# A change to a kernel

A Trainium2 kernel in raw Bass. Each change is traced through the code before it is run; then its result is given, and at the end why.

## The inputs

From the reference program:

~~~python
kernel_name = 'mk_xattn_seq_d1_seqx_r4_0bd340'
~~~

The reference program's inputs, by name, type and shape:

~~~text
x: float32 [8, 112, 256]
ctx_1024: float32 [8, 375, 256]
L0_xattn_W_qkv: float32 [768, 256]
L0_xattn_b_qkv: float32 [768]
L0_xattn_W_o: float32 [256, 256]
L0_xattn_b_o: float32 [256]
L0_xattn_ln_gamma: float32 [256]
L0_xattn_ln_beta: float32 [256]
~~~

## The kernel

This version passes the check below. Parts that the changes do not touch are left out, as marked.

~~~python
from contextlib import ExitStack
import numpy as np
import concourse.bass as bass
from concourse import mybir
F32 = mybir.dt.float32
F32R = mybir.dt.float32r
ACT = mybir.ActivationFunctionType
ALU = mybir.AluOpType
AX_X = mybir.AxisListType.X
B, Q, KV, D, H, DK = 8, 112, 375, 256, 16, 16
EPS = 1e-5
PART = 128
EC = D // PART
NC = 3
KC = KV // NC
KVP = KV + 1
NP = H // 2
NG = H // 4
UNITS = NG * NC
GB = 4
VW = DK + 1
SIDES = 2 * DK
KROW = NP * KVP
Q_STACKS = ((0, 1), (1, 1 + GB), (1 + GB, B))
NQ = len(Q_STACKS)
HP = NP // 2
SPREAD = PART // SIDES
PRODUCTS = ((0, 0), (0, 1), (1, 0))
# ... lines 29 to 61 stand in the diff
for _n in range(B * UNITS):
    _h = MAX_HEADS[-1].stop if MAX_HEADS else EARLY_HEADS
    MAX_HEADS.append(range(_h, min(B * H, _h + (FIRST_HEADS[_n] if _n < len(FIRST_HEADS) else HEADS[_n % UNITS]))))
assert MAX_HEADS[-1].stop == B * H
def build(nc, x_nat, xT, ctxT, wT, woT, b_cols, bv_cols, b_o, gamma, beta, out):
    ctx = ExitStack()
    with ctx:
        def sb(name, shape, dt=F32):
            return ctx.enter_context(nc.sbuf_tensor(name, shape, dt))
        def sem(name):
            return ctx.enter_context(nc.semaphore(name))
# ... lines 73 to 76 left out
        wo = sb("wo", [PART, EC, D])
        x_space = sb("x_space", [PART, B * D])
        x_raw = x_space[:, 0:EC * B * Q].rearrange("p (e n) -> p e n", e=EC)
        xb = x_space[0:Q, :].rearrange("q (b d) -> q b d", b=B)
# ... lines 81 to 86 left out
        q_stack = [sb(f"q_stack{k}", [PART, 2, NP, b1 - b0, Q], F32R) for k, (b0, b1) in enumerate(Q_STACKS)]
# ... lines 88 to 90 left out
        ident = sb("ident", [PART, PART])
# ... lines 92 to 96 left out
        mx = [sb(f"mx{i}", [Q, 2, NP]) for i in range(2)]
        neg_m = [sb(f"neg_m{i}", [Q, 2, 2, NP], F32R) for i in range(2)]
        shift = [sb(f"shift{i}", [2 * 2 * NP, Q], F32R) for i in range(2)]
        o_raw = [sb(f"o_raw{i}", [PART, NG * Q]) for i in range(2)]
        bv_rows = o_raw[0][:, 0:EC * Q].rearrange("p (e q) -> p e q", e=EC)
        rden = sb("rden", [Q, H, 1])
        o_norm = [sb(f"o_norm{i}", [Q, H, DK]) for i in range(2)]
        o_normT = [sb(f"o_normT{i}", [PART, EC, Q]) for i in range(2)]
        z = [sb(f"z{i}", [Q, D]) for i in range(2)]
        stats = sb("stats", [Q, 6])
        mv = [sb(f"mv{i}", [Q, 2]) for i in range(2)]
        var_eps = sb("var_eps", [Q, 1])
        minus_half = sb("minus_half", [Q, 1])
        rstd = sb("rstd", [Q, 1])
        yo = [sb(f"yo{i}", [Q, D]) for i in range(2)]
# ... lines 112 to 119 stand in the diff
        x_in = [sem(f"x_in{g}") for g in range(NQ)]
        c_in = [sem(f"c_in{i}") for i in range(2)]
        q_in = [[sem(f"q_in{k}_{side}") for side in range(2)] for k in range(NQ)]
        k_in = [[sem(f"k_in{i}_{t}") for t in range(2)] for i in range(3)]
        shift_in = [sem(f"shift_in{i}") for i in range(2)]
        stored = [sem(f"stored{i}") for i in range(2)]
        w_hi, w_lo, wv_lo, x_hi, x_lo = sem("w_hi"), sem("w_lo"), sem("wv_lo"), sem("x_hi"), sem("x_lo")
        c_hi, c_lo, c_pad = sem("c_hi"), sem("c_lo"), sem("c_pad")
        ident_clear, ident_ready = sem("ident_clear"), sem("ident_ready")
        pv_clear = sem("pv_clear")
        k_ones = [sem(f"k_ones{i}") for i in range(3)]
        q_clear = [sem(f"q_clear{k}") for k in range(NQ)]
        v_ones, bv_ready = sem("v_ones"), sem("bv_ready")
        m_full = [sem(f"m_full{i}") for i in range(len(JOBS))]
        q_hi, q_lo, k_hi, k_lo = sem("q_hi"), sem("q_lo"), sem("k_hi"), sem("k_lo")
        v_ready = sem("v_ready")
        max_full, max_read = sem("max_full"), sem("max_read")
        neg_hi, neg_ready, shift_ready = sem("neg_hi"), sem("neg_ready"), sem("shift_ready")
        st_full, exp_done, pv_done = sem("st_full"), sem("exp_done"), sem("pv_done")
        o_raw_ready, rden_ready = sem("o_raw_ready"), sem("rden_ready")
        o_norm_ready, o_normT_ready = sem("o_norm_ready"), sem("o_normT_ready")
# ... lines 141 to 149 stand in the diff
        def m_job(*job):
            m = [job in jobs for jobs in JOBS].index(True)
            return m, JOBS[m].index(job)
        last_read = {
            "Q": lambda k, t: (q_lo, 2 * k + t + 1),
            "K": lambda b, t: (k_lo, 2 * b + t + 1),
            "V": lambda b, n: (v_ready, 2 * b + n + 1),
            "BIAS": lambda: (bias_ready, 1),
            "MT": lambda b: (shift_ready, b + 1),
# ... lines 159 to 164 stand in the diff
            eng.wait_ge(m_full[m], n + 1)
            return m_bank[m]
        def q_pair(a):
            return 2 * (a % HP) + a // HP
        def q_parts(k):
            return q_first if k == 0 else q_hl
        def q_width(k):
            return (Q_STACKS[k][1] - Q_STACKS[k][0]) * Q
        def q_rows(k):
            return slice(Q_STACKS[k][0] * Q, Q_STACKS[k][1] * Q)
        def stack_q(queue, k, side):
            n = Q_STACKS[k][1] - Q_STACKS[k][0]
            queue.wait_ge(q_hi, 2 * k + 2)
            queue.wait_ge(q_lo, 2 * k + 2)
            queue.wait_ge(q_clear[k], 2 if k == 1 else 1)
            for slot, part in enumerate((0, 0, 1)):
                first = SPREAD * DK * side + slot
                to = q_stack[k][first:first + SPREAD * (DK - 1) + 1:SPREAD, side, :, :, :]
                at = 64 * side
# ... lines 184 to 186 left out
                ).then_inc(q_in[k][side], 16)
        block = ctx.enter_context(nc.Block())
        @block.sync
        def _(sp):
# ... lines 191 to 209 left out
            def stack_k(b, t):
# ... lines 211 to 216 left out
                for slot, part in enumerate((0, 1, 0)):
                    last = SPREAD * (SIDES - 1) + slot
# ... lines 219 to 256 left out
        def _(pool):
            nc.gpsimd.memset(q_stack[0][:].bitcast(F32), 0.0).then_inc(q_clear[0], 1)
            nc.gpsimd.memset(k_stack[0][:].bitcast(F32), 1.0).then_inc(k_ones[0], 1)
            nc.gpsimd.memset(k_stack[1][:].bitcast(F32), 1.0).then_inc(k_ones[1], 1)
            at = slice(2 * D, 3 * D)
            pool.wait_ge(w_hi, W_ORDER.index(2) + 1)
# ... lines 263 to 266 left out
            nc.gpsimd.memset(q_stack[1][:, 1, :, :, :].bitcast(F32), 0.0).then_inc(q_clear[1], 1)
            nc.gpsimd.memset(k_stack[2][:].bitcast(F32), 1.0).then_inc(k_ones[2], 1)
            def context_lo(b):
                pool.wait_ge(c_hi, b + 1)
                nc.gpsimd.tensor_tensor(c_hl[b % 2][:, 1, :, :], c_raw[b % 2][:, :, :],
                                        c_hl[b % 2][:, 0, :, :].bitcast(F32), op=ALU.subtract).then_inc(c_lo, 1)
            pool.wait_ge(c_lo, 2)
            context_lo(2)
            nc.gpsimd.memset(ident[:, :], 0.0).then_inc(ident_clear, 1)
            pool.wait_ge(ident_clear, 1)
            nc.gpsimd.affine_select(out=ident[:, :], in_=ident[:, :], compare_op=ALU.not_equal, fill=1.0,
                                    base=0, pattern=[[-1, PART]], channel_multiplier=1).then_inc(ident_ready, 1)
            nc.gpsimd.memset(minus_half[:, :], -0.5).then_inc(half_ready, 1)
            pool.wait_ge(x_lo, 2)
            pool.wait_ge(x_hi, 3)
# ... lines 282 to 300 stand in the diff
                for b in range(B):
                    nc.gpsimd.tensor_tensor(xb[:, b, :], xb[:, b, :], bo_rows[:, :], op=ALU.add).then_inc(xb_ready, 1)
            pool.wait_ge(const_in, 48)
            pool.wait_ge(half_ready, 1)
            def inverse_deviation(b):
# ... lines 306 to 313 stand in the diff
            def scale_rows(b):
                pool.wait_ge(y_ready, b + 1)
                if b >= 2:
                    pool.wait_ge(stored[b % 2], 16 * (b // 2))
                nc.gpsimd.tensor_tensor(yo[b % 2][:, :], z[b % 2][:, :], g_rows[:, :],
                                        op=ALU.mult).then_inc(y_scaled, 1)
                pool.wait_ge(y_scaled, b + 1)
                nc.gpsimd.tensor_tensor(yo[b % 2][:, :], yo[b % 2][:, :], be_rows[:, :],
                                        op=ALU.add).then_inc(yo_ready, 1)
            for i in range(B + 2):
                if i >= 2:
                    inverse_deviation(i - 2)
                if 2 <= i < B + 1:
                    scale_rows(i - 2)
                if i + AHEAD + 1 < B:
# ... lines 329 to 334 stand in the diff
            def load_w(k):
                act.dma_start(w_raw[:, :, k * D:(k + 1) * D], wsrc[:, :, k * D:(k + 1) * D]).then_inc(w_in[k], 16)
            load_w(1)
            act.dma_start(bqk[:, :], b_cols).then_inc(bqk_in, 16)
            def x_hi_part(k):
                act.wait_ge(x_in[k], 16)
                nc.scalar.copy(x_hl[:, 0, :, q_rows(k)], x_raw[:, :, q_rows(k)]).then_inc(x_hi, 1)
            def w_hi_part(k):
                act.wait_ge(w_in[k], 16)
                nc.scalar.copy(w_hl[0][:, :, k * D:(k + 1) * D], w_raw[:, :, k * D:(k + 1) * D]).then_inc(w_hi, 1)
            def context_hi(b):
                act.wait_ge(c_in[b % 2], 16 * (b // 2 + 1))
                if b < 2:
                    act.wait_ge(c_pad, b + 1)
                else:
                    wait_full(act, "V", b - 2, 1)
                nc.scalar.copy(c_hl[b % 2][:, 0, :, :], c_raw[b % 2][:, :, :]).then_inc(c_hi, 1)
            def q_hi_part(k, t):
                src = wait_full(act, "Q", k, t)
                if k == 2:
                    for side in range(2):
                        act.wait_ge(q_in[1][side], 48)
                n = Q_STACKS[k][1] - Q_STACKS[k][0]
                nc.scalar.activation(q_parts(k)[:, 0, t, 0:n, :],
                                     src[:, 0:q_width(k)].rearrange("p (b q) -> p b q", b=n),
                                     ACT.Identity,
                                     bias=bqk[:, t:t + 1]).then_inc(q_hi, 1)
            def k_hi_part(b, t):
                src = wait_full(act, "K", b, t)
# ... lines 364 to 367 left out
            def v_part(b, n):
                src = wait_full(act, "V", b, n)
                if b >= VR:
                    act.wait_ge(pv_done, NG * (b - VR + 1))
                else:
                    act.wait_ge(v_ones, b + 1)
                c0, chunks = (0, 2) if n == 0 else (2, 1)
                nc.scalar.copy(v_sb[b % VR][0:KC, c0:c0 + chunks, :, 0:DK],
                               src[0:KC, 0:chunks * D].rearrange("p (c h d) -> p c h d", c=chunks, h=H)
                               ).then_inc(v_ready, 1)
# ... lines 378 to 385 left out
            for t in range(2):
                q_hi_part(0, t)
            context_hi(1)
            for n in range(2):
                v_part(0, n)
            x_hi_part(1)
            for t in range(2):
                k_hi_part(1, t)
            context_hi(2)
            for t in range(2):
                q_hi_part(1, t)
# ... lines 397 to 404 stand in the diff
                act.dma_start(q_stack[k][SPREAD - 1:2 * SPREAD:SPREAD, :, :, b - Q_STACKS[k][0], :]
# ... lines 406 to 415 stand in the diff
                act.wait_ge(pv_done, NG * (b + 1))
# ... lines 417 to 423 stand in the diff
                               src[:, 0:EC * Q].rearrange("p (k q) -> p k q", k=EC)).then_inc(o_normT_ready, 1)
            for i in range(B):
                for u in range(UNITS):
                    n = UNITS * i + u
                    act.wait_ge(st_full, n + 1)
                    if n >= PR:
# ... lines 430 to 440 stand in the diff
                    if u - 1 == U_ONT and i >= 1:
# ... lines 442 to 456 stand in the diff
                at = q_rows(k)
                nc.vector.tensor_tensor(x_hl[:, 1, :, at], x_raw[:, :, at], x_hl[:, 0, :, at].bitcast(F32),
                                        op=ALU.subtract).then_inc(x_lo, 1)
            def w_lo_part(k):
                dve.wait_ge(w_hi, W_ORDER.index(k) + 1)
                at = slice(k * D, (k + 1) * D)
                nc.vector.tensor_tensor(w_hl[1][:, :, at], w_raw[:, :, at], w_hl[0][:, :, at].bitcast(F32),
                                        op=ALU.subtract).then_inc(w_lo, 1)
            def context_lo(b):
                dve.wait_ge(c_hi, b + 1)
                nc.vector.tensor_tensor(c_hl[b % 2][:, 1, :, :], c_raw[b % 2][:, :, :],
                                        c_hl[b % 2][:, 0, :, :].bitcast(F32), op=ALU.subtract).then_inc(c_lo, 1)
            def context_hi(b):
                dve.wait_ge(c_in[b % 2], 16 * (b // 2 + 1))
                wait_full(dve, "V", b - 2, 1)
                nc.vector.tensor_copy(c_hl[b % 2][:, 0, :, :], c_raw[b % 2][:, :, :]).then_inc(c_hi, 1)
            def q_lo_part(k, t):
                m, _ = m_job("Q", k, t)
                dve.wait_ge(q_hi, 2 * k + t + 1)
                n = Q_STACKS[k][1] - Q_STACKS[k][0]
                nc.vector.scalar_tensor_tensor(
                    out=q_parts(k)[:, 1, t, 0:n, :],
                    in0=m_bank[m][:, 0:q_width(k)].rearrange("p (b q) -> p b q", b=n),
                    scalar=bqk[:, t:t + 1], in1=q_parts(k)[:, 0, t, 0:n, :].bitcast(F32),
                    op0=ALU.add, op1=ALU.subtract).then_inc(q_lo, 1)
            def k_lo_part(b, t):
                m, _ = m_job("K", b, t)
                dve.wait_ge(k_hi, 2 * b + t + 1)
                nc.vector.scalar_tensor_tensor(
                    out=k_hl[b % 2][:, 1, t, :], in0=m_bank[m][:, 0:KVP], scalar=bqk[:, 2 + t:3 + t],
                    in1=k_hl[b % 2][:, 0, t, :].bitcast(F32), op0=ALU.add, op1=ALU.subtract).then_inc(k_lo, 1)
            def bias_rows():
                src = wait_full(dve, "BIAS")
                dve.wait_ge(const_in, 48)
                nc.vector.tensor_tensor(bo_rows[:, :], src[0:Q, 0:D], bo_rows[:, :], op=ALU.add).then_inc(bias_ready, 1)
# ... lines 492 to 496 left out
            for t in range(2):
                k_lo_part(0, t)
            for t in range(2):
                q_lo_part(0, t)
            context_lo(1)
            for i in range(1, VR):
                nc.vector.memset(v_sb[i][:, :, :, DK:VW], 1.0).then_inc(v_ones, 1)
            x_lo_part(1)
            for t in range(2):
                k_lo_part(1, t)
# ... lines 507 to 513 stand in the diff
                hi = neg_m[b % 2][:, 0, :, :]
                nc.vector.tensor_tensor(hi, mx[b % 2][:, :, :], mx[b % 2][:, :, :], op=ALU.max).then_inc(neg_hi, 1)
                dve.wait_ge(neg_hi, b + 1)
                nc.vector.tensor_tensor(neg_m[b % 2][:, 1, :, :], mx[b % 2][:, :, :], hi.bitcast(F32),
                                        op=ALU.subtract).then_inc(neg_ready, 1)
            def take_shift(b):
                src = wait_full(dve, "MT", b)
                if b >= 2:
                    dve.wait_ge(shift_in[b % 2], 16 * (b // 2))
                nc.vector.tensor_copy(shift[b % 2][:, :], src[0:2 * 2 * NP, 0:Q]).then_inc(shift_ready, 1)
            def normalise(b):
                src = wait_full(dve, "OT", b)[0:Q, :].rearrange("p (h c) -> p h c", h=H)
                nc.vector.reciprocal(rden[:, :, :], src[:, :, DK:VW]).then_inc(rden_ready, 1)
                dve.wait_ge(rden_ready, b + 1)
                nc.vector.tensor_tensor(o_norm[b % 2][:, :, :], src[:, :, 0:DK],
                                        rden[:, :, :].to_broadcast([Q, H, DK]), op=ALU.mult
                                        ).then_inc(o_norm_ready, 1)
            def layer_norm(b):
                src = wait_full(dve, "OUT", b)
                dve.wait_ge(xb_ready, b + 1)
                if b >= 2:
                    dve.wait_ge(y_scaled, b - 1)
                nc.vector.tensor_tensor(z[b % 2][:, :], src[0:Q, D:2 * D], xb[:, b, :], op=ALU.add).then_inc(z_ready, 1)
                dve.wait_ge(z_ready, b + 1)
                nc.vector.bn_stats(stats[:, :], z[b % 2][:, :]).then_inc(stats_ready, 1)
                dve.wait_ge(stats_ready, b + 1)
                nc.vector.bn_aggr(mv[b % 2][:, :], stats[:, :]).then_inc(mv_ready, 1)
            def scale_to_norm(b):
                dve.wait_ge(rstd_ready, b + 1)
                nc.vector.tensor_scalar(z[b % 2][:, :], z[b % 2][:, :], mv[b % 2][:, 0:1], rstd[:, 0:1], op0=ALU.subtract,
                                        op1=ALU.mult).then_inc(y_ready, 1)
            def take_bv():
                dve.wait_ge(bv_in, 32)
                for e in range(EC):
                    last = nc.vector.tensor_copy(bv_rows[:, e, :], bv[:, e:e + 1].to_broadcast([PART, Q]))
                last.then_inc(bv_ready, 1)
            for n in range(H):
                head_max(n)
# ... lines 552 to 598 stand in the diff
            nc.vector.scalar_tensor_tensor(out=yo[b % 2][:, :], in0=yo[b % 2][:, :], scalar=rstd[:, 0:1],
                                           in1=be_rows[:, :], op0=ALU.mult, op1=ALU.add).then_inc(last_ready, 1)
        @block.tensor
        def _(pe):
            def claim(*job):
                m, n = m_job(*job)
                if n >= 1:
                    kind, *at = JOBS[m][n - 1]
                    done, count = last_read[kind](*at)
                    pe.wait_ge(done, count)
                return m_bank[m], m_full[m]
            def project(dst, lhs, rhs, hi, rhs_lo, lhs_lo):
                for k, ((a, c), parts) in enumerate(zip(PRODUCTS, (hi, (rhs_lo,), (lhs_lo,)))):
                    for semaphore, count in parts:
                        pe.wait_ge(semaphore, count)
                    for e in range(EC):
                        last = nc.tensor.matmul(dst, lhs(a, e), rhs(c, e), start=(k + e == 0),
# ... lines 616 to 619 left out
            def q_project(k, t):
                dst, full = claim("Q", k, t)
                project(dst[:, 0:q_width(k)], lambda a, e: w_hl[a][:, e, t * PART:(t + 1) * PART],
                        lambda a, e: x_hl[:, a, e, q_rows(k)],
                        ((x_hi, k + 1), (w_hi, w_split(0))), (x_lo, k + 1), (w_lo, w_split(0))).then_inc(full, 1)
            def k_project(b, t):
                dst, full = claim("K", b, t)
                project(dst[:, 0:KVP], lambda a, e: w_hl[a][:, e, D + t * PART:D + (t + 1) * PART],
                        lambda a, e: c_hl[b % 2][:, a, e, :],
                        ((c_hi, b + 1), (w_hi, w_split(1))), (c_lo, b + 1), (w_lo, w_split(1))).then_inc(full, 1)
            def v_project(b, c):
                if c != 1:
                    claim("V", b, c // 2)
                m, _ = m_job("V", b, c // 2)
                last = project(m_bank[m][0:KC, (c % 2) * D:(c % 2 + 1) * D],
                               lambda a, e: c_hl[b % 2][:, a, e, c * KC:(c + 1) * KC],
                               lambda a, e: w_hl[a][:, e, 2 * D:3 * D],
                               ((c_hi, b + 1), (w_hi, w_split(2))), (wv_lo, 1), (c_lo, b + 1))
                if c != 0:
                    last.then_inc(m_full[m], 1)
            def scores_for_max(n):
                b, h = n // H, n % H
                if h % (H // 2) == 0:
                    pe.wait_ge(k_in[b % 3][h // (H // 2)], 48 * (b // 3 + 1))
# ... lines 644 to 653 stand in the diff
                dst, full = claim("MT", b)
                pe.wait_ge(neg_ready, b + 1)
                nc.tensor.transpose(dst[0:2 * 2 * NP, 0:Q], neg_m[b % 2][:, :, :, :].rearrange("q l s a -> q (l s a)").bitcast(F32),
                                    ident[0:Q, 0:Q]).then_inc(full, 1)
            def shifted_scores(i, u):
                n, g, c = UNITS * i + u, u // NC, u % NC
# ... lines 660 to 669 stand in the diff
            def values(b, g, chunks=range(NC)):
# ... lines 671 to 681 stand in the diff
                if chunks[-1] == NC - 1:
                    last.then_inc(pv_done, 1)
            def transpose_o(b):
                dst, full = claim("OT", b)
                pe.wait_ge(o_raw_ready, b + 1)
                for g in range(NG):
                    last = nc.tensor.transpose(dst[0:Q, g * PART:(g + 1) * PART],
                                               o_raw[b % 2][:, g * Q:(g + 1) * Q], ident[:, :])
                last.then_inc(full, 1)
            def transpose_o_norm(b):
                dst, full = claim("ONT", b)
                pe.wait_ge(o_norm_ready, b + 1)
                flat = o_norm[b % 2][:, :, :].rearrange("q h d -> q (h d)")
                for k in range(EC):
                    last = nc.tensor.transpose(dst[:, k * Q:(k + 1) * Q], flat[:, k * PART:(k + 1) * PART],
                                               ident[0:Q, 0:Q])
                last.then_inc(full, 1)
            def out_project(b):
                dst, full = claim("OUT", b)
                pe.wait_ge(o_normT_ready, b + 1)
                for k in range(EC):
# ... lines 703 to 708 stand in the diff
                for e in range(EC):
                    last = nc.tensor.matmul(dst[0:Q, 0:D], bv_rows[:, e, :], wo[:, e, :], start=(e == 0),
                                            stop=(e == EC - 1))
                last.then_inc(full, 1)
            pe.wait_ge(v_ones, 1)
            flat = v_sb[0][:, :, :, :].rearrange("p c h d -> p (c h d)")
            for _ in range(WARM):
                nc.tensor.matmul(mx_bank[0][:, 0:256], flat[:, 0:PART], flat[:, 0:256], start=True, stop=True)
            for t in range(2):
                k_project(0, t)
            for t in range(2):
                q_project(0, t)
            for c in range(NC):
                v_project(0, c)
            for t in range(2):
                k_project(1, t)
            projects = {"K": k_project, "Q": q_project, "V": v_project}
            for n in range(H):
                scores_for_max(n)
                if n in EARLY_JOBS:
                    kind, *at = EARLY_JOBS[n]
# ... lines 730 to 743 stand in the diff
                    heads = MAX_HEADS[UNITS * i + u]
# ... lines 745 to 776 stand in the diff
def kernel(x, ctx_1024, L0_xattn_W_qkv, L0_xattn_b_qkv, L0_xattn_W_o, L0_xattn_b_o, L0_xattn_ln_gamma,
           L0_xattn_ln_beta):
    import concourse.bacc as bacc
    from concourse.bass_utils import run_bass_kernel_spmd
    x, ctx_1024, w, b, w_o = (np.asarray(a) for a in (x, ctx_1024, L0_xattn_W_qkv, L0_xattn_b_qkv, L0_xattn_W_o))
    w_rows = np.concatenate([by_stack(w[0:D]), by_stack(w[D:2 * D]), w[2 * D:]])
    b_qk = np.concatenate([by_stack(b[0:D]), by_stack(b[D:2 * D])])
    arrays = {
        "x_nat": x,
        "xT": x.reshape(B * Q, D).T,
# ... lines 787 to 802 left out
~~~

## The check

Each version is built for the chip and then run in the instruction-level simulator with its race detector on. The run must end, and the outputs must be finite and agree with the reference within bounds. A version can fail by a data race, a semaphore race, a deadlock, NaN or inf, wrong values, a read of memory that it has not written, or a refusal by the build. The simulator fills memory that was never written with NaN and refuses most reads of bytes that still belong to an earlier tile.

## Change 1, to the kernel above

~~~diff
--- before.py
+++ after.py
@@ -29,33 +29,39 @@
 AHEAD = 3
 VR = AHEAD + 1
 PR = 3 * NC
+MR = 3
 Q1_SPLIT = 5
 U_K = (0, 2)
-U_V = (3, 5, 9)
-U_OT, U_ONT, U_OUT = 4, 8, 11
+U_V = (3, 5, 8)
+U_OT, U_ONT, U_OUT = 5, 9, 11
 U_BIAS = 4
+U_Q = (5, 10)
 U_NEGATE, U_MT, U_SHIFT = 5, 7, 9
-U_CONTEXT = 6
-HEADS = (2, 1, 1, 2, 1, 1, 1, 2, 1, 1, 2, 1)
+U_CONTEXT = 7
+HEADS = (1, 1, 2, 1, 2, 1, 1, 1, 2, 1, 2, 1)
 EARLY_HEADS = H + 4
 EARLY_JOBS = {1: ("Q", 1, 0), 3: ("Q", 1, 1), 5: ("V", 1, 0), 7: ("V", 1, 1), 9: ("V", 1, 2), 11: ("K", 2, 0),
-              13: ("K", 2, 1)}
-M0_JOBS = [("K", 0, 0), ("V", 0, 0), ("Q", 1, 0), ("K", 2, 0), ("V", 2, 0)]
-M1_JOBS = [("K", 0, 1), ("V", 0, 1), ("Q", 1, 1), ("K", 2, 1), ("V", 2, 1)]
-S0_JOBS = [("Q", 0, 0), ("K", 1, 0), ("V", 1, 0), ("MT", 0), ("Q", 2, 0)]
-S1_JOBS = [("Q", 0, 1), ("K", 1, 1), ("V", 1, 1), ("Q", 2, 1)]
-for _i in range(B + 1):
+              13: ("K", 2, 1), 14: ("V", 2, 0), 15: ("V", 2, 1)}
+M0_JOBS = [("K", 0, 0), ("V", 0, 0), ("Q", 1, 0), ("K", 2, 0)]
+M1_JOBS = [("K", 0, 1), ("V", 0, 1), ("Q", 1, 1), ("K", 2, 1)]
+S0_JOBS = [("Q", 0, 0), ("K", 1, 0), ("V", 1, 0), ("MT", 0), ("V", 2, 1)]
+S1_JOBS = [("Q", 0, 1), ("K", 1, 1), ("V", 1, 1), ("V", 2, 0)]
+for _i in range(B):
     if _i + AHEAD < B:
-        M0_JOBS += [("K", _i + AHEAD, 0), ("V", _i + AHEAD, 0)]
+        M0_JOBS += [("K", _i + AHEAD, 0), ("V", _i + AHEAD, 0), ("V", _i + AHEAD, 1)]
         M1_JOBS.append(("K", _i + AHEAD, 1))
     if _i == 0:
-        M1_JOBS.append(("BIAS",))
+        M1_JOBS += [("BIAS",), ("Q", 2, 0)]
     if _i >= 1:
-        M1_JOBS += [("OT", _i - 1), ("ONT", _i - 1), ("OUT", _i - 1)]
+        M1_JOBS.append(("OT", _i - 1))
     if _i + 1 < B:
-        M0_JOBS.append(("MT", _i + 1))
-    if _i + AHEAD < B:
-        M0_JOBS.append(("V", _i + AHEAD, 1))
+        M1_JOBS.append(("MT", _i + 1))
+    if _i == 0:
+        M1_JOBS.append(("Q", 2, 1))
+    if _i >= 1:
+        M1_JOBS += [("ONT", _i - 1), ("OUT", _i - 1)]
+M0_JOBS += [("OT_HALF", 0), ("ONT_HALF", 0), ("OUT", B - 1)]
+M1_JOBS += [("OT_HALF", 1), ("ONT_HALF", 1)]
 JOBS = (M0_JOBS, M1_JOBS, S0_JOBS, S1_JOBS)
 FIRST_HEADS = (2, 3, 2, 3, 2)
 MAX_HEADS = []
@@ -112,8 +118,8 @@
         def bank(name):
             return ctx.enter_context(nc.psum_tensor(name, [PART, 512], F32))
         st_bank = [bank(f"st_bank{i}") for i in range(2)]
-        mx_bank = [bank(f"mx_bank{i}") for i in range(2)]
-        pv_bank = [bank(f"pv_bank{i}") for i in range(2)]
+        mx_bank = [bank(f"mx_bank{i}") for i in range(MR)]
+        pv_bank = bank("pv_bank")
         m_bank = [bank(f"m_bank{i}") for i in range(2)] + st_bank
         bqk_in, bv_in, const_in, xb_in = sem("bqk_in"), sem("bv_in"), sem("const_in"), sem("xb_in")
         w_in = [sem(f"w_in{k}") for k in range(3)]
@@ -141,9 +147,14 @@
         bias_ready, xb_ready = sem("bias_ready"), sem("xb_ready")
         z_ready, stats_ready, mv_ready = sem("z_ready"), sem("stats_ready"), sem("mv_ready")
         half_ready, var_ready = sem("half_ready"), sem("var_ready")
+        half_taken, half_norm, half_normT = sem("half_taken"), sem("half_norm"), sem("half_normT")
         last_scaled, last_ready = sem("last_scaled"), sem("last_ready")
         rstd_ready, y_ready, y_scaled, yo_ready = sem("rstd_ready"), sem("y_ready"), sem("y_scaled"), sem("yo_ready")
         W_ORDER = (1, 0, 2)
+        WIDE = UNITS * (B - 2) + UNITS // 2
+        wide_ring = st_bank + mx_bank
+        def st_of(n):
+            return st_bank[n % 2] if n < WIDE else wide_ring[(n - WIDE) % len(wide_ring)]
         WARM = 4
         def q_stack_of(b):
             return [b0 <= b < b1 for b0, b1 in Q_STACKS].index(True)
@@ -159,6 +170,8 @@
             "OT": lambda b: (o_norm_ready, b + 1),
             "ONT": lambda b: (o_normT_ready, b + 1),
             "OUT": lambda b: (z_ready, b + 1),
+            "OT_HALF": lambda k: (half_norm, k + 1),
+            "ONT_HALF": lambda k: (half_normT, k + 1),
         }
         def wait_full(eng, *job):
             m, n = m_job(*job)
@@ -282,19 +295,20 @@
             at = q_rows(2)
             nc.gpsimd.tensor_tensor(x_hl[:, 1, :, at], x_raw[:, :, at], x_hl[:, 0, :, at].bitcast(F32),
                                     op=ALU.subtract).then_inc(x_lo, 1)
+            context_lo(3)
             for tile, source in ((bv, bv_cols), (wo, woT.rearrange("(e p) n -> p e n", p=PART))):
                 pool.dma_start(tile[:], source).then_inc(bv_in, 16)
             for tile, source in ((bo_rows, b_o), (g_rows, gamma), (be_rows, beta)):
                 pool.dma_start(tile[:], source.partition_broadcast(Q)).then_inc(const_in, 16)
-            context_lo(3)
-            for t in range(2):
-                wait_full(pool, "Q", 2, t)
-            for side in range(2):
-                for a in range(NP):
-                    last = nc.gpsimd.memset(q_stack[2][:, side, a, :, :].bitcast(F32), 0.0)
-            last.then_inc(q_clear[2], 1)
             pool.wait_ge(x_lo, 3)
             pool.dma_start(xb[:, :, :], x_nat.rearrange("b q d -> q b d")).then_inc(xb_in, 16)
+            def clear_q():
+                for t in range(2):
+                    wait_full(pool, "Q", 2, t)
+                for side in range(2):
+                    for a in range(NP):
+                        last = nc.gpsimd.memset(q_stack[2][:, side, a, :, :].bitcast(F32), 0.0)
+                last.then_inc(q_clear[2], 1)
             def bias_into_x():
                 pool.wait_ge(bias_ready, 1)
                 pool.wait_ge(xb_in, 16)
@@ -306,8 +320,9 @@
                 pool.wait_ge(mv_ready, b + 1)
                 if b >= 1:
                     pool.wait_ge(y_ready, b)
-                nc.gpsimd.tensor_scalar(var_eps[:, :], mv[b % 2][:, 1:2], EPS, None,
-                                        op0=ALU.add).then_inc(var_ready, 1)
+                if b < B - 1:
+                    nc.gpsimd.tensor_scalar(var_eps[:, :], mv[b % 2][:, 1:2], EPS, None,
+                                            op0=ALU.add).then_inc(var_ready, 1)
                 pool.wait_ge(var_ready, b + 1)
                 nc.gpsimd.tensor_tensor(rstd[:, :], var_eps[:, :], minus_half[:, :],
                                         op=ALU.pow).then_inc(rstd_ready, 1)
@@ -329,6 +344,7 @@
                     context_lo(i + AHEAD + 1)
                 if i == 0:
                     bias_into_x()
+                    clear_q()
         @block.scalar
         def _(act):
             wsrc = wT.rearrange("(e p) n -> p e n", p=PART)
@@ -397,8 +413,10 @@
             for n in range(2):
                 v_part(1, n)
             x_hi_part(2)
+            context_hi(3)
             for t in range(2):
                 k_hi_part(2, t)
+            v_part(2, 0)
             def stack_shift(b):
                 k = q_stack_of(b)
                 act.wait_ge(shift_ready, b + 1)
@@ -406,10 +424,7 @@
                               .rearrange("l s a q -> l (s a) q").bitcast(F32),
                               shift[b % 2][:, :].bitcast(F32)).then_inc(shift_in[b % 2], 16)
             stack_shift(0)
-            for n in range(2):
-                v_part(2, n)
-            for t in range(2):
-                q_hi_part(2, t)
+            v_part(2, 1)
             act.wait_ge(w_lo, 2)
             act.wait_ge(wv_lo, 1)
             def take_o(b):
@@ -417,7 +432,17 @@
                 if b >= 2:
                     m, n = m_job("OT", b - 2)
                     act.wait_ge(m_full[m], n + 1)
-                nc.scalar.copy(o_raw[b % 2][:, :], pv_bank[b % 2][:, 0:NG * Q]).then_inc(o_raw_ready, 1)
+                nc.scalar.copy(o_raw[b % 2][:, :], pv_bank[:, 0:NG * Q]).then_inc(o_raw_ready, 1)
+            def take_half(k):
+                b = B - 1
+                act.wait_ge(pv_done, NG * b + NG // 2 * (k + 1))
+                if k == 0:
+                    wait_full(act, "OT", b - 2)
+                at = slice(NG // 2 * Q * k, NG // 2 * Q * (k + 1))
+                nc.scalar.copy(o_raw[b % 2][:, at], pv_bank[:, at]).then_inc(half_taken, 1)
+            def take_half_t(k):
+                src = wait_full(act, "ONT_HALF", k)
+                nc.scalar.copy(o_normT[(B - 1) % 2][:, k, :], src[:, 0:Q]).then_inc(half_normT, 1)
             def take_o_norm_t(b):
                 src = wait_full(act, "ONT", b)
                 nc.scalar.copy(o_normT[b % 2][:, :, :],
@@ -430,11 +455,11 @@
                         act.wait_ge(pv_done, (n - PR) // NC + 1)
                     nc.scalar.activation(
                         p_tile[0:KC, n % PR, :, :],
-                        st_bank[n % 2][0:KC, 0:4 * Q].rearrange("p (j q) -> p j q", j=4),
+                        st_of(n)[0:KC, 0:4 * Q].rearrange("p (j q) -> p j q", j=4),
                         ACT.Exp, scale=float(DK) ** -0.5).then_inc(exp_done, 1)
                     if u == U_SHIFT and i + 1 < B:
                         stack_shift(i + 1)
-                    if u == 2 and i >= 1:
+                    if u == (2 if i < B - 1 else 4) and i >= 1:
                         take_o(i - 1)
                     if u - 1 in U_K and i + AHEAD < B:
                         k_hi_part(i + AHEAD, U_K.index(u - 1))
@@ -442,15 +467,19 @@
                         take_o_norm_t(i - 1)
                     if u - 1 in U_V[1:] and i + AHEAD < B:
                         v_part(i + AHEAD, U_V[1:].index(u - 1))
-            take_o(B - 1)
-            take_o_norm_t(B - 1)
+                    if u - 1 in U_Q and i == 0:
+                        q_hi_part(2, U_Q.index(u - 1))
+                    if u == 9 and i == B - 1:
+                        take_half(0)
+            take_half_t(0)
+            take_half(1)
+            take_half_t(1)
         @block.vector
         def _(dve):
             for i in range(2):
                 nc.vector.memset(c_raw[i][:, :, KV:KVP], 0.0).then_inc(c_pad, 1)
             nc.vector.memset(v_sb[0][:, :, :, :], 1.0).then_inc(v_ones, 1)
-            for i in range(2):
-                nc.vector.memset(pv_bank[i][:, :], 0.0).then_inc(pv_clear, 1)
+            nc.vector.memset(pv_bank[:, :], 0.0).then_inc(pv_clear, 1)
             nc.vector.memset(q_stack[1][:, 0, 0:Q1_SPLIT, :, :].bitcast(F32), 0.0).then_inc(q_clear[1], 1)
             def x_lo_part(k):
                 dve.wait_ge(x_hi, k + 1)
@@ -507,7 +536,7 @@
             def head_max(n):
                 b, h = n // H, n % H
                 dve.wait_ge(max_full, n + 1)
-                nc.vector.tensor_reduce(mx[b % 2][:, h % 2, q_pair(h // 2):q_pair(h // 2) + 1], mx_bank[n % 2][0:Q, 0:KV],
+                nc.vector.tensor_reduce(mx[b % 2][:, h % 2, q_pair(h // 2):q_pair(h // 2) + 1], mx_bank[n % MR][0:Q, 0:KV],
                                         axis=AX_X, op=ALU.max, negate=True).then_inc(max_read, 1)
             def negate(b):
                 dve.wait_ge(max_read, H * (b + 1))
@@ -552,47 +581,60 @@
                 if n - 4 in range(2):
                     q_lo_part(1, n - 4)
             negate(0)
-            k_lo_part(2, 0)
             take_shift(0)
-            k_lo_part(2, 1)
-            context_hi(3)
-            take_bv()
-            for t in range(2):
-                q_lo_part(2, t)
+            for t in range(2):
+                k_lo_part(2, t)
             for n in range(H, EARLY_HEADS):
                 head_max(n)
             for i in range(B):
                 for u in range(UNITS):
                     heads = MAX_HEADS[UNITS * i + u]
+                    if u - 1 == U_MT and i + 1 < B:
+                        take_shift(i + 1)
                     for n in heads[:1]:
                         head_max(n)
                     if u - 1 in U_K and i + AHEAD < B:
                         k_lo_part(i + AHEAD, U_K.index(u - 1))
-                    if u - 1 == U_OT and i >= 1:
+                    if u - 1 == U_OT + (i == B - 1) and i >= 1:
                         normalise(i - 1)
                     if u == U_NEGATE and i + 1 < B:
                         negate(i + 1)
-                    if u - 1 == U_MT and i + 1 < B:
-                        take_shift(i + 1)
                     if u == 0 and i >= 2:
                         layer_norm(i - 2)
                     if u == 2 and i >= 2:
                         scale_to_norm(i - 2)
                     if u == U_CONTEXT and i + AHEAD + 1 < B:
                         context_hi(i + AHEAD + 1)
+                    if u == 1 and i == 0:
+                        take_bv()
                     if u - 1 == U_BIAS and i == 0:
                         bias_rows()
+                    if u - 1 in U_Q and i == 0:
+                        q_lo_part(2, U_Q.index(u - 1))
                     for n in heads[1:]:
                         head_max(n)
+            def normalise_half(k):
+                src = wait_full(dve, "OT_HALF", k)[0:Q, 0:H // 2 * PART // 4].rearrange("p (h c) -> p h c", h=H // 2)
+                at = slice(H // 2 * k, H // 2 * (k + 1))
+                nc.vector.reciprocal(rden[:, at, :], src[:, :, DK:VW]).then_inc(rden_ready, 1)
+                dve.wait_ge(rden_ready, B + k)
+                nc.vector.tensor_tensor(o_norm[(B - 1) % 2][:, at, :], src[:, :, 0:DK],
+                                        rden[:, at, :].to_broadcast([Q, H // 2, DK]), op=ALU.mult
+                                        ).then_inc(half_norm, 1)
+            normalise_half(0)
             layer_norm(B - 2)
-            normalise(B - 1)
+            normalise_half(1)
             scale_to_norm(B - 2)
-            layer_norm(B - 1)
             b = B - 1
+            last = wait_full(dve, "OUT", b)[0:Q, D:2 * D]
+            nc.vector.bn_stats(stats[:, :], last).then_inc(stats_ready, 1)
+            dve.wait_ge(stats_ready, b + 1)
+            nc.vector.bn_aggr(mv[b % 2][:, :], stats[:, :]).then_inc(mv_ready, 1)
             dve.wait_ge(mv_ready, b + 1)
+            nc.vector.tensor_scalar(var_eps[:, :], mv[b % 2][:, 1:2], EPS, None, op0=ALU.add).then_inc(var_ready, 1)
             dve.wait_ge(const_in, 48)
             dve.wait_ge(stored[b % 2], 16 * (b // 2))
-            nc.vector.scalar_tensor_tensor(out=yo[b % 2][:, :], in0=z[b % 2][:, :], scalar=mv[b % 2][:, 0:1],
+            nc.vector.scalar_tensor_tensor(out=yo[b % 2][:, :], in0=last, scalar=mv[b % 2][:, 0:1],
                                            in1=g_rows[:, :], op0=ALU.subtract, op1=ALU.mult).then_inc(last_scaled, 1)
             dve.wait_ge(last_scaled, 1)
             dve.wait_ge(rstd_ready, B)
@@ -644,10 +686,10 @@
                 k = q_stack_of(b)
                 if h < 2 and b == Q_STACKS[k][0]:
                     pe.wait_ge(q_in[k][h], 48)
-                if n >= 2:
-                    pe.wait_ge(max_read, n - 1)
+                if n >= MR:
+                    pe.wait_ge(max_read, n - MR + 1)
                 side = h % 2
-                nc.tensor.matmul(mx_bank[n % 2][0:Q, 0:KVP],
+                nc.tensor.matmul(mx_bank[n % MR][0:Q, 0:KVP],
                                  q_stack[k][:, side, q_pair(h // 2), b - Q_STACKS[k][0], :],
                                  k_stack[b % 3][:, h // 2, :], start=True, stop=True).then_inc(max_full, 1)
             def transpose_max(b):
@@ -660,10 +702,15 @@
                 qk = q_stack_of(i)
                 if u == 0:
                     pe.wait_ge(shift_in[i % 2], 16 * (i // 2 + 1))
-                if n >= 2:
-                    pe.wait_ge(exp_done, n - 1)
+                if n < WIDE + 2:
+                    if n >= 2:
+                        pe.wait_ge(exp_done, n - 1)
+                elif n < WIDE + len(wide_ring):
+                    pe.wait_ge(max_read, B * H)
+                else:
+                    pe.wait_ge(exp_done, n - len(wide_ring) + 1)
                 for k in range(2):
-                    last = nc.tensor.matmul(st_bank[n % 2][0:KC, k * 2 * Q:(k + 1) * 2 * Q],
+                    last = nc.tensor.matmul(st_of(n)[0:KC, k * 2 * Q:(k + 1) * 2 * Q],
                                             k_stack[i % 3][:, 2 * g + k, c * KC:(c + 1) * KC],
                                             q_stack[qk][:, :, q_pair(2 * g + k), i - Q_STACKS[qk][0], :], start=True, stop=True)
                 last.then_inc(st_full, 1)
@@ -671,11 +718,11 @@
                 pe.wait_ge(exp_done, UNITS * b + NC * g + chunks[-1] + 1)
                 if g == 0 and chunks[0] == 0:
                     pe.wait_ge(v_ready, 2 * b + 2)
-                    if b >= 2:
-                        pe.wait_ge(o_raw_ready, b - 1)
+                    if b >= 1:
+                        pe.wait_ge(o_raw_ready, b)
                 for c in chunks:
                     for j in range(4):
-                        last = nc.tensor.matmul(pv_bank[b % 2][32 * j:32 * j + VW, g * Q:(g + 1) * Q],
+                        last = nc.tensor.matmul(pv_bank[32 * j:32 * j + VW, g * Q:(g + 1) * Q],
                                                 v_sb[b % VR][0:KC, c, 4 * g + j, :],
                                                 p_tile[0:KC, (UNITS * b + NC * g + c) % PR, j, :],
                                                 start=(c == 0), stop=(c == NC - 1))
@@ -703,6 +750,28 @@
                     last = nc.tensor.matmul(dst[0:Q, D:2 * D], o_normT[b % 2][:, k, :], wo[:, k, :],
                                             start=(k == 0), stop=(k == EC - 1))
                 last.then_inc(full, 1)
+            def transpose_half(k):
+                dst, full = claim("OT_HALF", k)
+                pe.wait_ge(half_taken, k + 1)
+                for g in range(2):
+                    at = (NG // 2 * k + g) * Q
+                    last = nc.tensor.transpose(dst[0:Q, g * PART:(g + 1) * PART], o_raw[(B - 1) % 2][:, at:at + Q],
+                                               ident[:, :])
+                last.then_inc(full, 1)
+            def residual():
+                pe.wait_ge(xb_ready, B)
+                nc.tensor.matmul(m_bank[0][0:Q, D:2 * D], ident[0:Q, 0:Q], xb[:, B - 1, :], start=True, stop=False)
+            def transpose_norm_half(k):
+                dst, full = claim("ONT_HALF", k)
+                pe.wait_ge(half_norm, k + 1)
+                flat = o_norm[(B - 1) % 2][:, :, :].rearrange("q h d -> q (h d)")
+                nc.tensor.transpose(dst[:, 0:Q], flat[:, k * PART:(k + 1) * PART], ident[0:Q, 0:Q]).then_inc(full, 1)
+            def out_half(k):
+                pe.wait_ge(half_normT, k + 1)
+                last = nc.tensor.matmul(m_bank[0][0:Q, D:2 * D], o_normT[(B - 1) % 2][:, k, :], wo[:, k, :],
+                                        start=False, stop=(k == 1))
+                if k == 1:
+                    last.then_inc(m_full[0], 1)
             def bias_of_values():
                 pe.wait_ge(bv_ready, 1)
                 dst, full = claim("BIAS")
@@ -730,14 +799,12 @@
                     projects[kind](*at)
             pe.wait_ge(ident_ready, 1)
             transpose_max(0)
-            for c in range(NC):
-                v_project(2, c)
-            for t in range(2):
-                q_project(2, t)
+            v_project(2, 2)
             for n in range(H, EARLY_HEADS):
                 scores_for_max(n)
-            pe.wait_ge(q_lo, 2 * NQ)
-            pe.wait_ge(pv_clear, 2)
+            for n in range(2):
+                pe.wait_ge(v_ready, 2 * 2 + n + 1)
+            pe.wait_ge(pv_clear, 1)
             for i in range(B):
                 for u in range(UNITS):
                     shifted_scores(i, u)
@@ -745,32 +812,40 @@
                     for n in heads[:1]:
                         scores_for_max(n)
                     n = UNITS * i + u
-                    if i == B - 1 and u % NC == 1 and u > 1:
+                    late = n > WIDE
+                    if i == B - 1 and u in (5, 8, 11):
                         values(i, u // NC - 1)
-                    elif u % (2 * NC) == 1 and n > 1:
+                    elif u % (2 * NC) == 1 + late and n > 2 and not (i == B - 1 and u > 2):
                         for group in (n // NC - 2, n // NC - 1):
                             values(*divmod(group, NG))
                     if u in U_K and i + AHEAD < B:
                         k_project(i + AHEAD, U_K.index(u))
-                    if u == U_OT and i >= 1:
+                    if u == U_OT + (i == B - 1) and i >= 1:
                         transpose_o(i - 1)
                     if u == U_BIAS and i == 0:
                         bias_of_values()
+                    if u in U_Q and i == 0:
+                        q_project(2, U_Q.index(u))
+                    if u == U_MT and i + 1 < B:
+                        transpose_max(i + 1)
                     if u == U_ONT and i >= 1:
                         transpose_o_norm(i - 1)
-                    if u == U_MT and i + 1 < B:
-                        transpose_max(i + 1)
+                    if u == 10 and i == B - 1:
+                        transpose_half(0)
+                        residual()
                     if u == U_OUT and i >= 1:
                         out_project(i - 1)
                     if u in U_V and i + AHEAD < B:
                         v_project(i + AHEAD, U_V.index(u))
                     for n in heads[1:]:
                         scores_for_max(n)
+            transpose_norm_half(0)
             values(B - 1, NG - 1, range(NC - 1))
             values(B - 1, NG - 1, range(NC - 1, NC))
-            transpose_o(B - 1)
-            transpose_o_norm(B - 1)
-            out_project(B - 1)
+            out_half(0)
+            transpose_half(1)
+            transpose_norm_half(1)
+            out_half(1)
 def by_stack(a):
     rest = a.shape[1:]
     return a.reshape(2, 4, 2, DK, *rest).transpose(0, 2, 3, 1, *range(4, 4 + len(rest))).reshape(D, *rest)
~~~

### Trace

1. Hunks in order.
- Constants: MR=3, new slots, new job lists for m_bank 0/1 and st_bank.
- PSUM: three mx_bank, one pv_bank; new semaphores half_taken, half_norm, half_normT; WIDE=78; wide_ring of five banks.
- Pool: context_lo(3) earlier, xb load earlier, clear_q deferred, var_eps skipped for b=7.
- Act: context_hi(3), v_part and q_hi_part(2) moved; take_half, take_half_t, st_of.
- DVE: take_shift first in its slot, normalise_half, new tail on PSUM.
- PE: ring waits, single pv_bank, residual and half projections.

2. Banks: 2+3+1+2 = 8, which fits.

3. Is xb loaded over live data? xb aliases x_raw. Pool runs `wait_ge(x_lo, 3)` before the DMA, and `x_hi >= 3` was waited earlier. The removed wait_full(Q,2) guarded matmuls reading x_hl, a different name. Both x_raw readers are complete.

4. clear_q waits on wait_full(pool,"Q",2,t), which PE issues at i=0, u=5 and u=10. Pool loop i=0 runs context_lo(4), needing c_hi=5 (DVE i=0, u=7), then bias_into_x and clear_q. context_lo(5) follows and is needed by k_project(5) at i=2, so no cycle forms. The stack_q(2) call site and any aliasing of q_stack[2] are left out. Batch 5 heads begin at n=80; EARLY_HEADS 20, plus 12, plus HEADS[5:] = 9 gives 41 after i=0, 57 after i=1, 73 after i=2, so Q stack 2 is first needed in i=3.

5. Does c_hi keep one order? It is now incremented by act for b=0..3, then by DVE for b>=4. Act context_hi(3) waits on wait_full(V,1,1) and c_in[1]>=32. c_hl[1] readers: k_project(1), v_project(1), all before that m_full on PE. The earlier pool/DVE reader context_lo(1) reads c_hl[1][0]; v_project(1) waited on c_lo>=2. DVE context_hi(4) waits on V,2,1, which is S0 job 4, issued after transpose_max(0). Is c_hi=4 ordered before it? DVE's i=0,u=1 k_lo_part(3,0) follows k_project(3,0), which waits c_hi>=4. The count is unambiguous.

6. Early phase for deadlock. EARLY 14: V(2,0) claims S1, previous V(1,1): v_ready>=4. n=15: c=1, no claim; S1[0:125, 256:512], incrementing m_full[3]. Act: v_part(1,·), x_hi_part(2), context_hi(3), k_hi(2), v_part(2,0), stack_shift(0), v_part(2,1). PE: transpose_max(0) claims S0 after V(1,0); v_project(2,2) claims S0 after MT0, shift_ready>=1. DVE: negate(0), take_shift(0), k_lo(2). No cycle. st_bank handover: PE waits v_ready>=5 and >=6, covering the last reads of both S banks; take_shift(0) is covered by the claim.

7. Job order against PE order, i=0. M0: K(3,0) u0, V(3,0) u3/u5, V(3,1) u8. M1: K(3,1) u2, BIAS u4, Q(2,0) u5, MT1 u7, Q(2,1) u10. For i>=1, M1: K u2, OT u5, MT u7, ONT u9, OUT u11. Lists match. Each claim's reader: k_lo at u1/u3, bias_rows u5, q_lo(2,0) u6, q_lo(2,1) u11, take_shift u8, normalise u6, take_o_norm_t u10, layer_norm at next u0, v_part u6/u9. DVE readers sit behind heads[:1] of their slot, which PE issues before the claims of that slot or earlier. K(3,0) claims after K(2,0): k_lo>=5, done early.

8. negate at u=5: max_read>=16(b+1). For i=0, 32 heads are needed: 20+12 = 32 by u=4. For i=1, 48: 41+HEADS[0:5]=7 gives 48 by u=4. Later trips repeat, and 128 is reached at i=6, u=4 (n=76). mx overwrite by batch b+2 stays on DVE after negate: batch 2's first head, n=32, comes in slot u=5 via heads[:1], into mx[0], while negate(1) reads mx[1].

9. Score ring. n=78, 79 use st_bank[0], [1], waiting exp_done>=77, 78: units 76, 77 used those banks. n=80..82 use mx_bank after max_read>=128. n=83 uses ring 0, exp_done>=79, unit 78. Act uses the same st_of.

10. values schedule. Fires at u=1, 7 until n=78; then u=2, 8. i=6: u1 (n=73) groups 22, 23; u7 is n=79, late, so u8 (n=80) groups 24, 25. i=7: u2 (n=86) groups 26, 27; u5, 8, 11 give groups 0, 1, 2 of batch 7; tail group 3. n=1 excluded. All covered once. p_tile wait at n=84: pv_done>=75//3+1=26, from n=80. n=87: >=27, from PE u2, needing exp_done>=84. n=93: >=29, PE u5 needing exp_done>=87 and o_raw_ready>=7. take_o(6) is at act u4, needing pv_done>=28. No cycle. For i=6: act n=81 needs pv>=25, from PE n=80, needing exp_done>=78. Closed.

11. Single pv_bank between batches: values(b,0) waits o_raw_ready>=b, which is take_o(b-1) at act u=2 after pv_done>=4b. take_o(6): o_raw[0] guarded by OT 4.

12. take_half(0) against values(7,2). Act at u=9 waits pv_done>=30, then reads `pv_bank[:, 0:224]`, all 128 partitions. PE at u=11 runs values(7,2): `wait_ge(exp_done, 84+6+3=93)`, then writes pv_bank columns 224:336 in all four quadrants. Is the read ordered before that write? PE at u=10 runs transpose_half(0), with `pe.wait_ge(half_taken, 1)`. That precedes u=11, so groups 2 and 3 are written after the read. take_half(1) waits pv_done>=32. o_raw[1] reuse: wait_full(OT,5). Closed. The claim of OT_HALF0 on M0 follows V(7,1): v_ready>=16.

13. residual(). It writes `m_bank[0][0:Q, 256:512]` with start=True directly after transpose_half(0), without a claim. transpose_half(0) increments m_full[0] on its last transpose; DVE normalise_half(0) then reads m_bank[0][0:Q, 0:256]. No semaphore orders the residual matmul with that read. The bytes are disjoint but the bank and quadrants coincide. The Trainium skill, "PSUM — Partial Sum Buffer", states that two engines on one bank and quadrant collide even at disjoint columns. DVE has no wait between max work and normalise_half(0) on a later PE increment: normalise(6) at u7 needs OT6, issued at u6. The pair is unordered.

14. Accumulation bits. transpose_norm_half(0) writes `dst[:, 0:Q]` in bank M0 between residual and out_half(0), which has start=False. The same skill page says a first_mm write clears the bits of the whole bank on written quadrants; whether this fp32 transpose carries first_mm is not printed. If it does, out_half(0) overwrites the residual and batch 7 loses x. This is met later than step 13.

15. Rest of tail. out_half(0) waits half_normT>=1, after act's read of M0. M1: OT_HALF1 claims after OUT 6, z_ready>=7. rden waits: 7 earlier increments, B+k = 8, 9. stats count 8 matches. var_eps written by DVE after scale_to_norm(6) waited rstd_ready>=7; pool waits var_ready>=8. take_half_t(0) overwrites o_normT[1], last read by out_project(5), before ONT_HALF0 on PE.

16. Weighing. No deadlock or count mismatch appears. The first fault is the unclaimed residual matmul into m_bank[0] against the DVE read in normalise_half(0), unordered on every schedule, though only a bank-granular detector reports it. Second is the possible loss of the residual, giving wrong values. The forecast is a PSUM bank conflict, with a pass possible if detection is by byte and the transpose leaves the bits set.

Verdict before the run: it fails with a data race (chance of passing: 30 in 100).

### Result

The version failed with a data race.

~~~text
PsumBankConflict: PSUM bank conflict (core 0): DVE READ(m_bank0) and the earlier PE WRITE(m_bank0) both use PSUM bank 6, partitions 0-31, and nothing orders them: the earlier instruction is PE instruction #1025 and engine DVE is only synchronized with PE instructions through #1024.
Prior Instruction I-2951 :  PE Matmult wait:S[xb_ready]>=8 out=[dt.float32@m_bank0_set+256:[[512, 112], [1, 256]]] in=[dt.float32@x_space_set+1792:[[2048, 112], [1, 256]], dt.float32@ident_set:[[128, 112], [1, 112]]] start_tensor_calc=True stop_tensor_calc=False tile_size=(128, 128) tile_position=(0, 0) 
Current Instruction I-1319 : DVE Reciprocal wait:S[m_full0]>=20 out=[dt.float32@rden_set:[[16, 112], [1, 8]]] in=[dt.float32@m_bank0_set+16:[[512, 112], [32, 8]]]  update:S[rden_ready]++1
~~~

## Trying a fix

Step 13 found it: PE #1025 is the residual matmul at `m_bank0_set+256`; `m_full0>=20`, raised by #1024, releases the reciprocal. The repair orders `residual()` after both half reads. Placing it behind `half_normT>=1` also puts it after `transpose_norm_half(0)`, whose `first_mm` step 14 feared.

~~~diff
--- before.py
+++ after.py
@@ -760,4 +760,5 @@
                 last.then_inc(full, 1)
             def residual():
+                pe.wait_ge(half_normT, 1)
                 pe.wait_ge(xb_ready, B)
                 nc.tensor.matmul(m_bank[0][0:Q, D:2 * D], ident[0:Q, 0:Q], xb[:, B - 1, :], start=True, stop=False)
@@ -833,5 +834,4 @@
                     if u == 10 and i == B - 1:
                         transpose_half(0)
-                        residual()
                     if u == U_OUT and i >= 1:
                         out_project(i - 1)
@@ -843,4 +843,5 @@
             values(B - 1, NG - 1, range(NC - 1))
             values(B - 1, NG - 1, range(NC - 1, NC))
+            residual()
             out_half(0)
             transpose_half(1)
~~~

`transpose_norm_half(0)` waits for DVE's `half_norm`, and `half_normT>=1` follows ACT's copy, so no reader of `m_bank[0]` is left when `residual()` writes. Both later transposes use `m_bank[1]`, so the accumulation bits survive until `out_half(1)`. `m_full` counts are unchanged, and ACT's `take_half_t(0)` waits on nothing that follows `residual()`, so no cycle forms. The remaining risk is a hidden fault in the tail after this reciprocal or in left-out lines. Chance of passing: 86 in 100.

The patched version passed the check.

The pass confirms that the placement behind `half_normT>=1` orders the residual after every earlier read of `m_bank[0]`, in the simulator and not on a chip. The patch cures the fault. It gives up the overlap of the residual with `normalise_half(0)`, which was the fault. There was none with `take_half_t(0)` to give up, since the increment that releases that copy came from a later PE instruction. The patch leaves `out_half(0)` repeating a wait. The move and the new wait were tested only together. Whether the fp32 transpose clears the bits stays untested.

## Why change 1 failed

The deciding rule comes from the Trainium skill, "PSUM — Partial Sum Buffer": two engines on one bank and quadrant must be ordered even at disjoint columns. Before the change the last output projection went through `claim("OUT", b)`, which waits for the last read of the bank's previous job. A chip would be harmed whenever the two overlap in time, with a collision error and mostly wrong data for the reader (not run on a chip).

The trace in hindsight. Step 13 decided it, naming the pair the message reports.

Step 7 is false for one reader: "DVE readers sit behind heads[:1] of their slot"; `take_shift` now comes before `heads[:1]`.

Step 10 gives two wrong counts. "n=87: >=27 … needing exp_done>=84": count 27 comes from group 26, needing 81. "pv>=25 … needing exp_done>=78": count 25 comes from group 24, needing 75. Neither opens a cycle.

Steps 7 and 11 give slots that are false for i = 7: there `transpose_o(6)` is at u=6 and `normalise(6)` at u=7, not u=5 and u=6, and `take_o(6)` is at u=4, not u=2, as steps 13 and 10 state. Step 7 also puts `layer_norm` "at next u0", which is false for `OUT` 6: `layer_norm(B - 2)` runs after the loop.

The result settles the doubt of step 16: the conflict is detected although the bytes are disjoint. The doubt of step 14, whether the transpose clears the residual's bits, stays open: in the patched version no transpose writes `m_bank[0]` between `residual()` and `out_half(1)`. Steps 3 and 4 rested on left-out lines: the buffer declarations and the `stack_q` call for stack 2.

To carry over. When a new matmul writes a PSUM bank without going through the kernel's claim on that bank, list the accesses of other engines that the earlier increments for that bank release. A VectorE or ScalarE access of the same bank and quadrant conflicts with it, even at disjoint columns, unless a semaphore orders the two.
